# A change to a kernel

A Trainium2 kernel in Tile for eight cores. Each change is traced through the code before it is run; then its result is given, and at the end why.

## The inputs

From the reference program:

~~~python
kernel_name = 'mk_cond_resid_d4_seqx_r4_c06ce8'
~~~

The reference program's inputs, by name, type and shape, before any split over the cores:

~~~text
x: bfloat16 [32, 256, 256]
cond_1024: bfloat16 [32, 256]
L0_cond_W_z: bfloat16 [256, 256]
L0_cond_U_z: bfloat16 [256, 256]
L0_cond_C_z: bfloat16 [256, 256]
L0_cond_b_z: bfloat16 [256]
L0_cond_W_r: bfloat16 [256, 256]
L0_cond_U_r: bfloat16 [256, 256]
L0_cond_C_r: bfloat16 [256, 256]
L0_cond_b_r: bfloat16 [256]
L0_cond_W: bfloat16 [256, 256]
L0_cond_U: bfloat16 [256, 256]
L0_cond_C: bfloat16 [256, 256]
L0_cond_b: bfloat16 [256]
L1_cond_W: bfloat16 [256, 512]
L1_cond_b: bfloat16 [256]
L1_cond_alpha: bfloat16 [256]
L2_cond_W_f: bfloat16 [256, 256]
L2_cond_b_f: bfloat16 [256]
L2_cond_W_i: bfloat16 [256, 256]
L2_cond_b_i: bfloat16 [256]
L2_cond_W_h: bfloat16 [256, 256]
L2_cond_b_h: bfloat16 [256]
L3_cond_base_up: bfloat16 [256, 256]
L3_cond_base_down: bfloat16 [256, 256]
L3_cond_ln_gamma: bfloat16 [256]
L3_cond_ln_beta: bfloat16 [256]
L3_cond_W1: bfloat16 [256, 256]
L3_cond_bias1: bfloat16 [256]
L3_cond_W2: bfloat16 [256, 8192]
L3_cond_bias2: bfloat16 [8192]
~~~

## The kernel

This version passes the check below.

~~~python
from contextlib import ExitStack, nullcontext
from concourse import bass, mybir
from concourse.masks import make_identity
from concourse.replica_groups import CoreAddress, get_dma_mask_from_physical, logical_to_physical_core_id
AF = mybir.ActivationFunctionType
OP = mybir.AluOpType
BF = mybir.dt.bfloat16
F32 = mybir.dt.float32
NB, T, D = 4, 256, 256
EPS2 = 1e-8
LIMIT0, LIMIT1 = 512 * 2.0**-14, 512 * 2.0**-12
SWEEPS = 256
RSQRT2 = 0.7071067811865476
NBT, NFT = 28, 12
NL1 = 4
def input_shard_spec():
    s = ("core_a", "core_b", "hbm")
    return {"x": (s, None, None), "L3_cond_W2": (None, s), "L3_cond_bias2": (s,)}
def kernel(tc, ins, outs):
    nc = tc.nc
    out = outs[0]
    V, S, G, PE = nc.vector, nc.scalar, nc.gpsimd, nc.tensor
    with tc.sbuf_pool(name="wp", bufs=1) as wp, tc.sbuf_pool(name="st", bufs=1) as st, tc.sbuf_pool(
        name="tp", bufs=2
    ) as tp, tc.psum_pool(name="pp", bufs=7) as pp, tc.psum_pool(name="pa", bufs=1) as pa:
        def ps(dt=F32):
            return pp.tile([128, 512 if dt is F32 else 1024], dt, name="ps", tag="ps")
        def ps2():
            return ps()[:].rearrange("p (b t) -> p b t", b=2)
        def tmp(name):
            return tp.tile([128, 2, T], BF, name=name, tag="b", bufs=NBT)
        def tmpf(name):
            return tp.tile([128, 2, T], F32, name=name, tag="f", bufs=NFT)
        acts = []
        def act(*a, **k):
            acts.append(S.activation(*a, **k))
        def act_copy(o, i):
            acts.append(S.copy(o, i))
        def loadw(name, eng, cols=D):
            t = wp.tile([128, 2, cols], BF, name="w_" + name)
            eng.dma_start(out=t[:], in_=ins[name].rearrange("(k p) c -> p k c", p=128))
            return t
        S.preload_act_table_set("sigmoid_and_others")
        warm = wp.tile([128, 512], BF, name="warm")
        V.memset(warm[:], 0.0)
        scratch = ps()
        for _ in range(12):
            PE.matmul(scratch[:], warm[:, 0:128], warm[:], start=True, stop=True)
        ident = wp.tile([128, 128], BF, name="ident")
        make_identity(nc, ident[:])
        rowsA = wp.tile([8, D], BF, name="rowsA")
        rowsB = wp.tile([128, D], BF, name="rowsB")
        G.memset(rowsB[:], 0.0)
        xin = wp.tile([128, NB, 2, D], BF, name="xin")
        def load_row(dst, i, name, eng):
            eng.dma_start(out=dst[i : i + 1, :], in_=ins[name].rearrange("(o d) -> o d", o=1))
        condall = wp.tile([32, D], BF, name="condall")
        for b in range(0, NB, 2):
            nc.sync.dma_start(out=xin[:, b : b + 2], in_=ins["x"][b : b + 2].rearrange("b (h p) d -> p b h d", p=128))
        pid = nc.sync.partition_id()
        nc.sync.dma_start(out=rowsA[0:4, :], in_=ins["cond_1024"][bass.ds(pid * NB, NB), :])
        Wz = loadw("L0_cond_W_z", nc.scalar)
        for i, n in enumerate(("L0_cond_b_z", "L0_cond_b_r", "L0_cond_b")):
            load_row(rowsA, 4 + i, n, nc.gpsimd)
        Wh = loadw("L0_cond_W", nc.scalar)
        Cz = loadw("L0_cond_C_z", nc.sync)
        Ch = loadw("L0_cond_C", nc.scalar)
        Wr = loadw("L0_cond_W_r", nc.sync)
        Cr = loadw("L0_cond_C_r", nc.scalar)
        Uz = loadw("L0_cond_U_z", nc.sync)
        Uh = loadw("L0_cond_U", nc.scalar)
        Ur = loadw("L0_cond_U_r", nc.sync)
        nc.gpsimd.dma_start(out=condall[:], in_=ins["cond_1024"][:, :])
        vecs = ["L1_cond_b", "L1_cond_alpha", "L2_cond_b_f", "L2_cond_b_i", "L2_cond_b_h", "L3_cond_ln_gamma",
                "L3_cond_ln_beta", "L3_cond_bias1"]
        for i, n in enumerate(vecs):
            load_row(rowsB, i, n, nc.sync)
        W1 = loadw("L3_cond_W1", nc.sync)
        L1W = loadw("L1_cond_W", nc.sync, 512)
        bias2 = wp.tile([128, 8], BF, name="bias2")
        nc.sync.dma_start(out=bias2[:], in_=ins["L3_cond_bias2"].rearrange("(m r) -> m r", r=8))
        W2 = loadw("L3_cond_W2", nc.sync, 1024)
        BD = loadw("L3_cond_base_down", nc.sync)
        BU = loadw("L3_cond_base_up", nc.sync)
        L2W = [loadw("L2_cond_" + n, nc.sync) for n in ("W_f", "W_i", "W_h")]
        vecT = wp.tile([128, 2, 16], F32, name="vecT")
        condT = wp.tile([128, 2, 4], BF, name="condT")
        BZ, BR, BH, B1, AL, BFG, BI, BHH, GA, BE, BB1 = 4, 5, 6, 8, 9, 10, 11, 12, 13, 14, 15
        def vec(i, e):
            return vecT[:, e, i : i + 1]
        def vectors(rows, n, at):
            p = ps(BF)
            for e in range(2):
                PE.transpose(p[:, e * 8 : e * 8 + n], rows[0:n, e * 128 : (e + 1) * 128], ident[0:n, 0:n])
            pv = p[:, 0:16].rearrange("p (e n) -> p e n", e=2)
            V.tensor_copy(vecT[:, :, at : at + n], pv[:, :, 0:n])
            if at == 0:
                V.tensor_copy(condT[:], pv[:, :, 0:4])
        xT = wp.tile([128, NB, 2, T], BF, name="xT")
        def xtrans(b):
            p = ps(BF)
            for e in range(2):
                for h in range(2):
                    PE.transpose(p[:, e * 256 + h * 128 : e * 256 + (h + 1) * 128], xin[:, b, h, e * 128 : (e + 1) * 128], ident[:])
            V.tensor_copy(xT[:, b], p[:, 0:512].rearrange("p (e t) -> p e t", e=2))
        v0 = wp.tile([128, 3, 2, 4], F32, name="v0")
        def cond0(m):
            C, bi = ((Cz, BZ), (Cr, BR), (Ch, BH))[m]
            pv = ps()
            for e in range(2):
                for k in range(2):
                    PE.matmul(pv[:, e * 4 : e * 4 + 4], C[:, k, e * 128 : (e + 1) * 128], condT[:, k], start=k == 0, stop=k == 1)
            for e in range(2):
                V.tensor_scalar(v0[:, m, e, :], pv[:, e * 4 : e * 4 + 4], vec(bi, e), None, op0=OP.add)
        xtrans(0)
        vectors(rowsA, 7, 0)
        cond0(0)
        cond0(2)
        xtrans(1)
        cond0(1)
        xtrans(2)
        xtrans(3)
        E2 = range(2)
        hbuf = [[st.tile([128, 2, 258], BF, name=f"h0_{b}_{i}") for i in range(2)] for b in range(NB)]
        for b in range(NB):
            for i in range(2):
                G.memset(hbuf[b][i][:, :, 0:1], 0.0)
        proj = [[None] * 3 for _ in range(NB)]
        rcur = [None] * NB
        hcur = [None] * NB
        flag = wp.tile([128, 2, NB], F32, name="flag")
        def sttile(name, b):
            return st.tile([128, 2, T], BF, name=f"{name}_{b}", tag=f"{name}_{b}")
        def one_minus(z):
            omz = tmpf("omz")
            G.tensor_scalar(omz[:], z[:], -1.0, 1.0, op0=OP.mult, op1=OP.add)
            return omz
        def scan_stage(z, hh, omz, hn):
            zhh = tmp("zhh")
            V.tensor_tensor(zhh[:], z[:], hh[:], op=OP.mult)
            for e in E2:
                V.tensor_tensor_scan(hn[:, e, 1:257], omz[:, e], zhh[:, e], 0.0, op0=OP.mult, op1=OP.add)
        def l0_first(b):
            got = {}
            for m, W, fn in ((0, Wz, AF.Sigmoid), (2, Wh, AF.Tanh), (1, Wr, AF.Sigmoid)):
                p = ps2()
                for e in E2:
                    for k in range(2):
                        PE.matmul(p[:, e], W[:, k, e * 128 : (e + 1) * 128], xT[:, b, k], start=k == 0, stop=k == 1)
                a = proj[b][m] = sttile(f"proj{m}", b)
                if m == 0:
                    dst = tmp("z")
                else:
                    dst = sttile("r" if m == 1 else "hh", b)
                got[m] = dst
                if m == 1:
                    for e in E2:
                        act(a[:, e], p[:, e], AF.Identity, bias=v0[:, m, e, b : b + 1])
                else:
                    V.tensor_tensor(a[:], p, v0[:, m, :, b : b + 1].to_broadcast([128, 2, T]), op=OP.add)
                act(dst[:], a[:], fn)
                if m == 0:
                    omz = one_minus(dst)
                if m == 2:
                    scan_stage(got[0], dst, omz, hbuf[b][0])
            rcur[b], hcur[b] = got[1], got[2]
            yield
        def gate_mm(b, m, U, rhs):
            p = ps2()
            PE.matmul(p, ident[:], proj[b][m][:], start=True, stop=False)
            for e in E2:
                for k in range(2):
                    PE.matmul(p[:, e], U[:, k, e * 128 : (e + 1) * 128], rhs[:, k, 0:T], start=False, stop=e == 1 and k == 1)
            return p
        def l0_iter(b, it, kind, last=False):
            hp = hbuf[b][(it + 1) % 2]
            hn = hbuf[b][it % 2]
            if kind == "F":
                act(rcur[b][:], gate_mm(b, 1, Ur, hp), AF.Sigmoid)
                yield
            rh, z = tmp("rh"), tmp("z")
            if kind != "Z":
                V.tensor_tensor(rh[:], rcur[b][:], hp[:, :, 0:T], op=OP.mult)
            act(z[:], gate_mm(b, 0, Uz, hp), AF.Sigmoid)
            omz = one_minus(z)
            yield
            if kind != "Z":
                act(hcur[b][:], gate_mm(b, 2, Uh, rh), AF.Tanh)
                yield
            scan_stage(z, hcur[b], omz, hn)
            yield
            if last:
                d = tmp("dif")
                G.tensor_tensor(d[:], hn[:, :, 1:257], hp[:, :, 1:257], op=OP.subtract)
                act(d[:], d[:], AF.Square, accum_out=flag[:, 0, b : b + 1])
        L1T = wp.tile([128, 4, D], BF, name="L1T")
        BUT = wp.tile([128, 2, D], BF, name="BUT")
        L2T = wp.tile([128, 3, 2, D], BF, name="L2T")
        leakd = wp.tile([128, 2, 128], mybir.dt.float16, name="leakd")
        leak = wp.tile([128, 2], F32, name="leak")
        lk = wp.tile([128, 2, 2], F32, name="lk")
        def wtrans(dst, src, cbs):
            p = ps(BF)
            for i, cb in enumerate(cbs):
                for o in range(2):
                    PE.transpose(p[:, i * 256 + o * 128 : i * 256 + (o + 1) * 128], src[:, o, cb * 128 : (cb + 1) * 128], ident[:])
            act_copy(dst, p[:, 0 : 256 * len(cbs)].rearrange("p (c o) -> p c o", o=256))
        def prep1():
            vectors(rowsB, 8, 8)
            wtrans(L1T[:], L1W, range(4))
            for e in range(2):
                V.tensor_scalar(leak[:, e : e + 1], vec(AL, e), -1.0, 1.0, op0=OP.mult, op1=OP.add)
                G.tensor_scalar(leakd[:, e], ident[:], leak[:, e : e + 1], None, op0=OP.mult)
                V.tensor_scalar(lk[:, e, 0:1], vec(AL, e), 0.0, 2.0, op0=OP.max, op1=OP.min)
                V.tensor_scalar(lk[:, e, 0:1], lk[:, e, 0:1], -1.0, 1.0, op0=OP.mult, op1=OP.add)
                V.tensor_scalar(lk[:, e, 1:2], lk[:, e, 0:1], -1.0, None, op0=OP.mult)
        def prep2():
            for m in range(3):
                wtrans(L2T[:, m], L2W[m], range(2))
            wtrans(BUT[:], BU, range(2))
        WD = st.tile([128, NB, 2, D], BF, name="WD")
        WU = st.tile([128, NB, 2, D], BF, name="WU")
        ad = {}
        def adapters_1():
            c4 = wp.tile([32, D], F32, name="c4")
            s4 = wp.tile([32, 8], F32, name="s4")
            rows2 = wp.tile([32, D], BF, name="rows2")
            V.tensor_reduce(s4[:, 0:1], condall[:], axis=mybir.AxisListType.X, op=OP.add)
            V.tensor_scalar(s4[:, 1:2], s4[:, 0:1], 1.0 / D, None, op0=OP.mult)
            V.tensor_scalar(c4[:], condall[:], s4[:, 1:2], None, op0=OP.subtract)
            sq = wp.tile([32, D], F32, name="sq")
            V.tensor_tensor(sq[:], c4[:], c4[:], op=OP.mult)
            V.tensor_reduce(s4[:, 2:3], sq[:], axis=mybir.AxisListType.X, op=OP.add)
            V.tensor_scalar(s4[:, 3:4], s4[:, 2:3], 1.0 / D, 1e-5, op0=OP.mult, op1=OP.add)
            G.memset(s4[:, 4:5], -0.5)
            G.tensor_tensor(s4[:, 5:6], s4[:, 3:4], s4[:, 4:5], op=OP.pow)
            V.tensor_scalar(rows2[:], c4[:], s4[:, 5:6], None, op0=OP.mult)
            p = ps(BF)
            for e in range(2):
                PE.transpose(p[:, e * 32 : e * 32 + 32], rows2[:, e * 128 : (e + 1) * 128], ident[0:32, 0:32])
            cT = wp.tile([128, 2, 32], BF, name="cT")
            for e in range(2):
                V.tensor_scalar(cT[:, e], p[:, e * 32 : e * 32 + 32], vec(GA, e), vec(BE, e), op0=OP.mult, op1=OP.add)
            p = ps()
            u = wp.tile([128, 2, 32], F32, name="u")
            er = wp.tile([128, 2, 32], F32, name="er")
            hT = wp.tile([128, 2, 32], BF, name="hT")
            for e in range(2):
                for k in range(2):
                    PE.matmul(p[:, e * 32 : e * 32 + 32], W1[:, k, e * 128 : (e + 1) * 128], cT[:, k], start=k == 0, stop=k == 1)
                V.tensor_scalar(u[:, e], p[:, e * 32 : e * 32 + 32], vec(BB1, e), None, op0=OP.add)
            act(er[:], u[:], AF.Erf, scale=RSQRT2)
            V.scalar_tensor_tensor(hT[:], er[:], 1.0, u[:], op0=OP.add, op1=OP.mult)
            ad["hT"] = hT
        wt = wp.tile([128, 8, 32], BF, name="wt")
        def adapters_2(cc):
            p = pa.tile([128, 512], F32, name="pa")
            W2v = W2[:].rearrange("p k (m r) -> p k m r", r=8)
            for r in range(8):
                for k in range(2):
                    PE.matmul(p[:, r * 32 : r * 32 + 32], W2v[:, k, :, r], ad["hT"][:, k], start=k == 0, stop=k == 1)
            snd = wp.tile([128, 8, 32], BF, name="snd")
            V.scalar_tensor_tensor(
                snd[:].rearrange("p s (b r) -> p r (s b)", r=8),
                p[:, 0:256].rearrange("p (r c) -> p r c", r=8),
                0.5,
                bias2[:].unsqueeze(2).to_broadcast([128, 8, 32]),
                op0=OP.mult,
                op1=OP.add,
            )
            cc.remote_dma_broadcast_einops(wt[:], snd[:], remote_sem=cc.sems[0], rearrange="R P S F -> S P R F")
            cc.wait_inc(cc.sems[0], 16, acquire=[wt[:]])
        def adapters_3():
            p = ps(BF)
            for g in range(8):
                PE.transpose(p[0:32, g * 128 : (g + 1) * 128], wt[:, g], ident[:])
            fac = wp.tile([32, 4, D], BF, name="fac")
            V.tensor_copy(fac[:], p[0:32, :].rearrange("p (q d) -> p q d", q=4))
            mask = wp.tile([32, NB], F32, name="mask")
            V.tensor_reduce(mask[:], ident[0:32, 0:32].rearrange("p (b r) -> p b r", r=8), axis=mybir.AxisListType.X, op=OP.add)
            ad["fac"], ad["mask"] = fac, mask
        def adapters_4(b):
            fac, mask = ad["fac"], ad["mask"]
            lm = tp.tile([32, 2, D], BF, name="lm")
            V.tensor_scalar(lm[:], fac[:, 1:3], mask[:, b : b + 1], None, op0=OP.mult)
            p = ps2()
            for e in range(2):
                PE.matmul(p[:, e], lm[:, 1, e * 128 : (e + 1) * 128], fac[:, 3], start=True, stop=True)
            V.tensor_tensor(WD[:, b], p, BD[:], op=OP.add)
            p = ps2()
            for e in range(2):
                PE.matmul(p[:, e], lm[:, 0, e * 128 : (e + 1) * 128], fac[:, 0], start=True, stop=True)
            V.tensor_tensor(WU[:, b], p, BUT[:], op=OP.add)
        x1 = [None] * NB
        x2 = [None] * NB
        pz1 = [None] * NB
        slope = [None] * NB
        last_step = [None] * NB
        hb1 = [[st.tile([128, 2, 258], BF, name=f"h1_{b}_{i}") for i in range(2)] for b in range(NB)]
        def add_bias(p, i, e):
            PE.matmul(p[:, e], rowsB[:, e * 128 : (e + 1) * 128], ident[:, i - 8 : i - 7].to_broadcast([128, T]), start=True, stop=False)
        def set_slope(b, y):
            sl = slope[b] = sttile("sl", b)
            act(sl[:], y, AF.Square)
            for e in E2:
                G.tensor_scalar(sl[:, e], sl[:, e], lk[:, e, 1:2], lk[:, e, 0:1], op0=OP.mult, op1=OP.add)
        def newton(b, i, gx, new_slope, last):
            hp = hb1[b][i % 2]
            hn = hb1[b][(i + 1) % 2]
            p = ps2()
            PE.matmul(p, ident[:], gx[:], start=True, stop=False)
            for e in E2:
                PE.matmul(p[:, e], leakd[:, e], hp[:, e, 1:257], start=False, stop=e == 1)
            y = tmp("y")
            act(y[:], p, AF.Tanh)
            yield
            if new_slope:
                set_slope(b, y[:])
            rho = tmp("rho")
            V.tensor_tensor(rho[:], y[:], hp[:, :, 2:258], op=OP.subtract)
            yield
            de = tmp("de")
            for e in E2:
                V.tensor_tensor_scan(de[:, e], slope[b][:, e], rho[:, e], 0.0, op0=OP.mult, op1=OP.add)
            V.tensor_tensor(hn[:, :, 2:258], hp[:, :, 2:258], de[:], op=OP.add)
            if last:
                last_step[b] = de
            yield
        def l1_first(b, h0):
            x1[b] = sttile("r", b)
            V.tensor_tensor(x1[b][:], xT[:, b], h0[:, :, 1:257], op=OP.add)
            for i in range(2):
                G.tensor_copy(hb1[b][i][:, :, 1], condT[:, :, b])
            p = ps2()
            for e in E2:
                add_bias(p, B1, e)
                for k in range(2):
                    PE.matmul(p[:, e], L1T[:, 2 + k, e * 128 : (e + 1) * 128], x1[b][:, k], start=False, stop=k == 1)
            yield
            pz1[b] = sttile("proj2", b)
            g = tmp("g")
            act(g[:], p, AF.Sigmoid)
            act_copy(pz1[b][:], p)
            yield
            gx = tmp("gx")
            V.tensor_tensor(gx[:], g[:], x1[b][:], op=OP.mult)
            act(hb1[b][0][:, :, 2:258], gx[:], AF.Tanh)
            yield
            yield from newton(b, 0, gx, True, False)
        def l1_iter(b, i, kind, last):
            hp = hb1[b][i % 2]
            if kind == "P":
                set_slope(b, hp[:, :, 2:258])
            p = ps2()
            PE.matmul(p, ident[:], pz1[b][:], start=True, stop=False)
            for e in E2:
                for k in range(2):
                    PE.matmul(p[:, e], L1T[:, k, e * 128 : (e + 1) * 128], hp[:, k, 1:257], start=False, stop=e == 1 and k == 1)
            g = tmp("g")
            act(g[:], p, AF.Sigmoid)
            yield
            gx = tmp("gx")
            V.tensor_tensor(gx[:], g[:], x1[b][:], op=OP.mult)
            yield
            yield from newton(b, i, gx, kind == "N", last)
        x3 = [None] * NB
        zer = wp.tile([128, T], BF, name="zer")
        V.memset(zer[:], 0.0)
        epsb = wp.tile([128, 1], F32, name="epsb")
        V.memset(epsb[:], EPS2)
        tri = wp.tile([128, T], BF, name="tri")
        G.memset(tri[:], 1.0)
        G.affine_select(out=tri[:], in_=tri[:], compare_op=OP.is_ge, fill=0.0, base=0, pattern=[[1, T]], channel_multiplier=-1)
        l2s = {}
        order = {}
        def l2_gates(b, h1):
            x2[b] = sttile("proj0", b)
            V.tensor_tensor(x2[b][:], x1[b][:], h1[:, :, 2:258], op=OP.add)
            f, ig, sm = tmpf("fg"), tmpf("ig"), tmpf("sm")
            n = tmp("n")
            for m, dst, bi, fn in ((0, f, BFG, AF.Sigmoid), (1, ig, BI, AF.Sigmoid), (2, n, BHH, AF.Identity)):
                p = ps2()
                for e in E2:
                    add_bias(p, bi, e)
                    for k in range(2):
                        order["gates"] = PE.matmul(p[:, e], L2T[:, m, k, e * 128 : (e + 1) * 128], x2[b][:, k], start=False, stop=k == 1)
                with tc.issue_after(order["bar"].ins) if "bar" in order else nullcontext():
                    act(dst[:], p, fn)
                if m == 1:
                    G.tensor_tensor(sm[:], f[:], ig[:], op=OP.add)
            l2s[b] = (f, ig, n, sm)
        def l2_eps(b):
            f, ig, n, sm = l2s[b]
            t, fe = tmpf("t"), tmpf("fe")
            G.tensor_scalar(t[:], sm[:], EPS2, EPS2 * EPS2, op0=OP.mult, op1=OP.add)
            G.tensor_tensor(fe[:], f[:], t[:], op=OP.add)
            l2s[b] = (fe, ig, n, sm)
        def l2_ln(bs):
            with ExitStack() as stack:
                for i in acts[-24:]:
                    stack.enter_context(tc.issue_after(i.ins))
                pre = S.preload_act_table_set("natural_log_exp_and_others")
            with tc.issue_after(pre.ins):
                for b in bs:
                    ln = tmpf("ln")
                    act(ln[:], l2s[b][3][:], AF.Ln, bias=epsb[:])
                    l2_eps(b)
                    act(l2s[b][3][:], ln[:], AF.Exp, scale=-1.0)
            order["bar"] = acts[-1]
        def l2_scan(b):
            fn, ig, n, rc = l2s[b]
            V.tensor_tensor(fn[:], fn[:], rc[:], op=OP.mult)
            nw = tmp("nw")
            G.tensor_tensor(nw[:], ig[:], rc[:], op=OP.mult)
            V.tensor_tensor(nw[:], nw[:], n[:], op=OP.mult)
            sf, q = tmp("sf"), tmp("q")
            for e in E2:
                V.tensor_tensor_scan(sf[:, e, ::-1], fn[:, e, ::-1], zer[:], 1.0, op0=OP.mult, op1=OP.add)
            V.tensor_tensor(nw[:], nw[:], sf[:], op=OP.mult)
            p = ps(BF)
            for e in E2:
                for h in range(2):
                    PE.transpose(p[:, (e * 2 + h) * 128 : (e * 2 + h + 1) * 128], nw[:, e, h * 128 : (h + 1) * 128], ident[:])
            nwT = tp.tile([128, 2, 2, 128], BF, name="nwT", tag="b", bufs=NBT)
            act_copy(nwT[:], p[:, 0:512].rearrange("p (e h d) -> p e h d", e=2, h=2))
            yield
            for e in E2:
                V.tensor_tensor_scan(q[:, e], fn[:, e], zer[:], vec(b, e), op0=OP.mult, op1=OP.add)
            p = ps2()
            PE.matmul(p, ident[:], x2[b][:], start=True, stop=False)
            for e in E2:
                PE.matmul(p[:, e], nwT[:, e, 0], tri[:], start=False, stop=False)
                PE.matmul(p[:, e, 128:256], nwT[:, e, 1], tri[:, 0:128], start=False, stop=False)
            PE.matmul(p, ident[:], q[:], start=False, stop=True)
            x3[b] = sttile("proj1", b)
            act_copy(x3[b][:], p)
            yield
        yout = [st.tile([128, 2, D], BF, name=f"yout_{b}") for b in range(NB)]
        def l3(b):
            p = ps2()
            for e in E2:
                for k in range(2):
                    PE.matmul(p[:, e], WD[:, b, k, e * 128 : (e + 1) * 128], x3[b][:, k], start=k == 0, stop=k == 1)
            mid = tmp("mid")
            act(mid[:], p, AF.Gelu)
            yield
            p = ps2()
            for h in range(2):
                for k in range(2):
                    PE.matmul(p[:, h], mid[:, k, h::2], WU[:, b, k], start=k == 0, stop=False)
                for k in range(2):
                    PE.matmul(p[:, h, k * 128 : (k + 1) * 128], x3[b][:, k, h::2], ident[:], start=False, stop=k == 1)
            act_copy(yout[b][:], p)
            yield
        every = [wp.tile([128, 8, 2 * D], BF, name=f"every_{b}") for b in range(NB)]
        GROUPS = [list(range(8))]
        def gather(cc, bs):
            def store(r, b, src):
                nc.sync.dma_start(out=out[r * NB + b].rearrange("(p h) d -> p (h d)", h=2), in_=src)
            def mask_to_zero(arm, r):
                base = arm.logical - arm.logical % 8
                return get_dma_mask_from_physical(logical_to_physical_core_id(base + r), logical_to_physical_core_id(base))
            for arm in tc.SwitchCoreId([mybir.EngineType.Pool, mybir.EngineType.SP], n=128):
                me = arm.logical % 8
                if me:
                    dst = CoreAddress.from_physical(logical_to_physical_core_id(arm.logical - me))
                    for b in bs:
                        cc.remote_dma(
                            every[b][:, me],
                            yout[b][:].rearrange("p h d -> p (h d)"),
                            remote_sem=cc.sems[b],
                            pid=dst.pnc,
                            routing_id=dst.rid,
                            dma_engine_mask=mask_to_zero(arm, me),
                        )
                else:
                    if bs[0] == 0:
                        cc.wait_entry_barrier(synchronizes=[e[:] for e in every])
                    for b in bs:
                        store(0, b, yout[b][:].rearrange("p h d -> p (h d)"))
                        cc.wait_inc(cc.sems[b], sum(mask_to_zero(arm, r).bit_count() for r in range(1, 8)), acquire=[every[b][:]])
                        nc.sync.dma_start(
                            out=out.rearrange("(r b) (p h) d -> b p r (h d)", b=NB, h=2)[b][:, 1:8], in_=every[b][:, 1:8]
                        )
        fall = wp.tile([1, 8, 1], F32, name="fall")
        again = wp.tile([1, 1], mybir.dt.int32, name="again")
        mine = wp.tile([1, 1], F32, name="mine")
        def converged():
            ok = wp.tile([128, 2, NB], BF, name="ok")
            ones = wp.tile([128, 1], BF, name="ones")
            G.memset(ones[:], 1.0)
            for layer, limit in enumerate((LIMIT0, LIMIT1)):
                V.tensor_scalar(ok[:, layer], flag[:, layer], limit, None, op0=OP.is_le)
            p = ps()
            PE.matmul(p[0:1, 0:8], ones[:], ok[:].rearrange("p l b -> p (l b)"), start=True, stop=True)
            V.tensor_reduce(mine[:], p[0:1, 0:8], axis=mybir.AxisListType.X, op=OP.add)
        def agree(cc):
            least = wp.tile([1, 1], F32, name="least")
            cc.remote_dma_broadcast_einops(fall[:], mine[:], remote_sem=cc.sems[NB], repeat="R p f -> S p R f")
            cc.wait_inc(cc.sems[NB], 16, acquire=[fall[:]])
            V.tensor_reduce(least[:], fall[:], axis=mybir.AxisListType.XY, op=OP.min)
            V.tensor_scalar(again[:], least[:], 128.0 * 2 * NB, None, op0=OP.is_lt)
        def recurrent(b):
            yield from l0_first(b)
            for it, kind in enumerate("GFZF", 1):
                yield from l0_iter(b, it, kind, last=it == 4)
            yield from l1_first(b, hbuf[b][0])
            for i, kind in enumerate("NPC", 1):
                yield from l1_iter(b, i, kind, i == NL1 - 1)
            if b < 2:
                l2_gates(b, hb1[b][NL1 % 2])
                yield
        def lockstep(gens, offsets):
            live = list(zip(offsets, gens))
            tick = 0
            while live:
                live = [(o, c) for o, c in live if tick < o or next(c, "end") != "end"]
                tick += 1
                yield
        def tail(b):
            yield from l2_scan(b)
            yield from l3(b)
        def schedule():
            yield from lockstep([recurrent(b) for b in range(NB)], range(NB))
            for bs in ((0, 1), (2, 3)):
                for b in bs:
                    if b >= 2:
                        l2_gates(b, hb1[b][NL1 % 2])
                with tc.issue_after(order["bar"].ins) if "bar" in order else nullcontext():
                    l2_ln(bs)
            with tc.issue_after(order["gates"].ins):
                adapters_3()
                for b in range(NB):
                    adapters_4(b)
            yield
            for step, _ in enumerate(lockstep([tail(b) for b in range(NB)], range(NB))):
                if step >= 2 and step < 4:
                    for b in range(2 * (step - 2), 2 * (step - 2) + 2):
                        de = last_step[b]
                        act(de[:], de[:], AF.Square, accum_out=flag[:, 1, b : b + 1])
                if step == 5:
                    converged()
                yield
        ticks = enumerate(schedule())
        def advance(upto):
            for tick in range(advance.at, upto):
                bar = order.get("bar")
                with tc.issue_after(bar.ins) if bar is not None else nullcontext():
                    if next(ticks, None) is None:
                        return
                    if tick in at:
                        at[tick]()
            advance.at = upto
        advance.at = 0
        at = {1: prep1, 2: adapters_1, 24: prep2}
        advance(4)
        with tc.collective(replica_groups=GROUPS, shared_outs=[wt[:]], sems=1) as cc:
            adapters_2(cc)
        advance(10)
        with tc.collective(replica_groups=GROUPS, shared_outs=[e[:] for e in every] + [fall[:]], sems=NB + 1) as cc:
            advance(1000)
            agree(cc)
            gather(cc, range(NB))
        redo = nc.values_load(again[0:1, 0:1], min_val=0, max_val=1)
        with tc.If(redo != 0):
            order.clear()
            for b in range(NB):
                for _ in l0_first(b):
                    pass
            with tc.For_i(0, SWEEPS // 2):
                for it in (1, 2):
                    for _ in lockstep([l0_iter(b, it, "F") for b in range(NB)], range(NB)):
                        pass
            for _ in lockstep([l1_first(b, hbuf[b][0]) for b in range(NB)], range(NB)):
                pass
            with tc.For_i(0, SWEEPS // 2):
                for i in (1, 2):
                    for _ in lockstep([l1_iter(b, i, "N", False) for b in range(NB)], range(NB)):
                        pass
            acts.clear()
            for bs in ((0, 1), (2, 3)):
                for b in bs:
                    l2_gates(b, hb1[b][1])
                l2_ln(bs)
                for _ in lockstep([tail(b) for b in bs], bs):
                    pass
            with tc.collective(replica_groups=GROUPS, shared_outs=[e[:] for e in every], sems=NB) as cc:
                for b in range(NB):
                    cc.remote_dma_broadcast_einops(
                        every[b][:], yout[b][:].rearrange("p h d -> p (h d)"), remote_sem=cc.sems[b], repeat="R p f -> S p R f"
                    )
                for b in range(NB):
                    cc.wait_inc(cc.sems[b], 16, acquire=[every[b][:]])
            for b in range(NB):
                nc.sync.dma_start(out=out.rearrange("(r b) (p h) d -> b p r (h d)", b=NB, h=2)[b], in_=every[b][:])
~~~

## The check

Each version is built for the chip and then run in the instruction-level simulator with its race detector on. The run must end, and the outputs must be finite and agree with the reference within bounds. A version can fail by a data race, a semaphore race, a deadlock, NaN or inf, wrong values, a read of memory that it has not written, or a refusal by the build. The simulator fills memory that was never written with NaN and refuses most reads of bytes that still belong to an earlier tile. Tile gives a tile its slot at its first write; tiles of one tag take their slots in the order in which the code first writes them, while other ready work may be reordered; a deadlock over slots is found when the kernel is built.

## Change 1, to the kernel above

~~~diff
--- before.py
+++ after.py
@@ -507,9 +507,16 @@
             yield from l1_first(b, hbuf[b][0])
             for i, kind in enumerate("NPC", 1):
                 yield from l1_iter(b, i, kind, i == NL1 - 1)
-            if b < 2:
-                l2_gates(b, hb1[b][NL1 % 2])
-                yield
+            l2_gates(b, hb1[b][NL1 % 2])
+            yield
+            if b == 1:
+                adapters_3()
+                adapters_4(0)
+                adapters_4(1)
+            if b == 2:
+                adapters_4(2)
+                adapters_4(3)
+            yield
         def lockstep(gens, offsets):
             live = list(zip(offsets, gens))
             tick = 0
@@ -522,16 +529,7 @@
             yield from l3(b)
         def schedule():
             yield from lockstep([recurrent(b) for b in range(NB)], range(NB))
-            for bs in ((0, 1), (2, 3)):
-                for b in bs:
-                    if b >= 2:
-                        l2_gates(b, hb1[b][NL1 % 2])
-                with tc.issue_after(order["bar"].ins) if "bar" in order else nullcontext():
-                    l2_ln(bs)
-            with tc.issue_after(order["gates"].ins):
-                adapters_3()
-                for b in range(NB):
-                    adapters_4(b)
+            l2_ln(range(NB))
             yield
             for step, _ in enumerate(lockstep([tail(b) for b in range(NB)], range(NB))):
                 if step >= 2 and step < 4:
~~~

### Trace

1. The hunks, in order.
   - Hunk 1, `recurrent`: the guard `if b < 2:` on `l2_gates(b, hb1[b][NL1 % 2])` goes, so all four batches run it there. It touches tag "f" (fg, ig, sm), tag "b" (n), st tile `proj0`, and tag "ps".
   - Hunk 1, tail: `adapters_3()`, `adapters_4(0)` and `adapters_4(1)` run in batch 1's generator, and `adapters_4(2)` and `adapters_4(3)` in batch 2's. These touch `fac`, `mask`, `lm`, `WD`, `WU` and tag "ps". One yield is added per batch.
   - Hunk 2, `schedule`: the pairwise gates and `l2_ln` become one `l2_ln(range(NB))`. The `issue_after` blocks on `order["bar"]` and `order["gates"]` go.

2. Ticks of the new gates. Yields before `l2_gates` for one batch: `l0_first` gives 1, iterations G, F, Z, F give 3+4+2+4 = 13, `l1_first` gives 3+3 = 6, and three `l1_iter` give 5 each, 15. The sum is 35. With offsets 0..3 the gates fall at ticks 35, 36, 37, 38. `prep2` runs at tick 24 and writes `L2T` and `BUT`, so both have writers before their readers.

3. Are the adapters' inputs written first? Segment 36 of batch 1 is tick 37, and of batch 2 it is tick 38. `wt` is acquired by `cc.wait_inc(cc.sems[0], 16, acquire=[wt[:]])` in `adapters_2`, traced after `advance(4)`. `adapters_3` at tick 37 comes later in the trace and fills `ad["fac"]` and `ad["mask"]`; `adapters_4(2)` at tick 38 finds both names. `BD` is loaded at the start. The removed `issue_after(order["gates"].ins)` only ordered PE issue; the data dependencies on `wt` are tracked by the framework regardless. These reads are covered.

4. Names in the second hunk. `l2_ln` takes `bs` and only iterates over it, so a `range` is fine. `for i in acts[-24:]` reads existing activations, and `order["bar"] = acts[-1]` is set once. At ticks 35..38 `"bar"` is not yet in `order`, so `l2_gates` takes `nullcontext()`. No missing key: `order["gates"]` is no longer read at all.

5. Tag "f" is the pool that changes most. `tmpf` gives `tag="f", bufs=NFT`, and NFT is 12. Its users are `one_minus` (omz), `l2_gates` (fg, ig, sm), `l2_ln` (ln) and `l2_eps` (t, fe). When do the omz tiles end? Batch 3's last layer-0 scan is around tick 16, and layer 1 uses no "f" tile, so all omz slots can be released without help from layer 2. At tick 35 the pool can be empty.

6. Hand count of live "f" tiles through the gates.
   - Tick 35, batch 0: fg0, ig0, sm0 are written; 3 held.
   - Tick 36, batch 1: 6 held.
   - Tick 37, batch 2: 9 held.
   - Tick 38, batch 3: 12 held.
   Could any be released by then? fg is read by `G.tensor_tensor(sm[:], f[:], ig[:], op=OP.add)` and again by `G.tensor_tensor(fe[:], f[:], t[:], op=OP.add)` in `l2_eps`. ig is read again by `G.tensor_tensor(nw[:], ig[:], rc[:], op=OP.mult)` in `l2_scan`. sm is read by Ln and by t, rewritten by Exp, and read in `l2_scan` as rc. So none of the twelve has had its last access when gates end.

7. First trip of `l2_ln(range(4))`, b = 0: `ln = tmpf("ln")`, then `act(ln[:], l2s[b][3][:], AF.Ln, bias=epsb[:])` is the thirteenth first write on tag "f" counted from the gates. It needs a slot, and 12 of 12 are held. What would free one?
   - An fg slot: needs the fe add of its batch, which first needs slots for t and fe. Those are first-written after ln0.
   - An ig slot: needs `l2_scan` of its batch, whose rc is sm after Exp; Exp reads ln of that batch, and ln has no slot.
   - An sm slot: same, freed only by `l2_scan`, after Exp.
   Every release depends on ln0 or on a tile of the tag first-written after it.

8. Can reordering rescue it? Ready work of other kinds may move ahead, but t0, fe0, ln1 and the rest are of the same tag and come after ln0 in first-write order. Even out of order, t0 alone would need a thirteenth slot. `l2_scan(0)` starts with `V.tensor_tensor(fn[:], fn[:], rc[:], op=OP.mult)`, where fn is fe0, which does not exist yet. Nothing ready remains that releases an "f" slot.

9. Does the same count indict the earlier form? There the first pair holds 6 after its gates, and ln, t, fe for two batches add at most 6: 12. Then fe, ig, sm of batches 0 and 1 hold 6, and the second pair's gates make 12. ln2 would be the thirteenth, but now fe0 and sm0 (after Exp) already exist, so `l2_scan(0)` on Vector and GpSimd is ready: `fn*rc` and `ig*rc` release ig0 and sm0. The ACT-only edge from `issue_after(order["bar"].ins)` does not hold those two instructions. So that form has a way out, because the first pair's `l2_ln` finished before the second pair's gates took slots. The new order removes that way out.

10. Remaining places. Tag "b" (28 buffers): four `n` tiles stay live through `l2_ln`, and the loop temporaries end within layer 1; small against 28. `lm` has its own tag with two buffers, written and read inside `adapters_4`. Tag "ps" tiles are evacuated by `V.tensor_tensor` or `act` in the same step. The redo branch still calls `l2_gates` and `l2_ln` in pairs followed by that pair's `tail`: 6 + 6 = 12 at most, so it fits. The second collective's semaphores are not altered.

11. Weighing. The slot cycle on tag "f" is independent of timing: twelve tiles held, the thirteenth needed by the only work that could release any. It is expected to be found when slots are assigned at build, before any simulated value exists. No other fault was found ahead of it. The forecast is a deadlock over the slots of tag "f", at the first Ln of `l2_ln(range(NB))`.

Verdict before the run: it deadlocks (chance of passing: 3 in 100).

### Result

The version deadlocked.

~~~text
concourse.bass_interp.DeadlockException: Deadlock detected!
Tile ln_1549 (needed by I-1550, InstActivation from kernel.py::36) is waiting for a slot of tag 'f' of pool 'tp' (bufs=12); all of that tag's slots are held by fg_1351, fg_1394, fg_1464, fg_1519, ig_1352, ig_1395, ig_1465, ig_1520, sm_1353, sm_1396, sm_1466, sm_1521.
If the tiles on a line above must be live at the same time, raise bufs= for their tag or give some of them another tag.
Core 0, ins I-1553, InstTensorScalarPtr from kernel.py::395 deadlocked waiting for instruction I-1550, InstActivation from kernel.py::36 to start in instruction I-1553
Core 0, ins I-1554, InstTensorTensor from kernel.py::396 deadlocked waiting for instruction I-1553, InstTensorScalarPtr from kernel.py::395 to complete in instruction I-1554
Core 0, ins I-1555, InstActivation from kernel.py::36 deadlocked waiting for instruction I-1553, InstTensorScalarPtr from kernel.py::395 to complete in instruction I-1555
Core 0, ins I-1555, InstActivation from kernel.py::36 deadlocked waiting for instruction I-1550, InstActivation from kernel.py::36 to complete in instruction I-1555
Core 0, ins I-1557, InstActivation from kernel.py::36 deadlocked waiting for instruction I-1554, InstTensorTensor from kernel.py::396 to start in instruction I-1557
Core 0, ins I-1560, InstTensorScalarPtr from kernel.py::395 deadlocked waiting for instruction I-1557, InstActivation from kernel.py::36 to start in instruction I-1560
Core 0, ins I-1561, InstTensorTensor from kernel.py::396 deadlocked waiting for instruction I-1560, InstTensorScalarPtr from kernel.py::395 to complete in instruction I-1561
Core 0, ins I-1562, InstActivation from kernel.py::36 deadlocked waiting for instruction I-1557, InstActivation from kernel.py::36 to complete in instruction I-1562
Core 0, ins I-1562, InstActivation from kernel.py::36 deadlocked waiting for instruction I-1560, InstTensorScalarPtr from kernel.py::395 to complete in instruction I-1562
[cut]
~~~

## Trying a fix

Steps 6 and 7 found this: `ln_1549` waits on tag 'f', whose 12 slots the message lists as four `fg`, four `ig` and four `sm` tiles. A repair must supply three slots for batch 0's ln, t and fe; `NFT` does so without splitting the merged `l2_ln`.

~~~diff
--- before.py
+++ after.py
@@ -12,5 +12,5 @@
 SWEEPS = 256
 RSQRT2 = 0.7071067811865476
-NBT, NFT = 28, 12
+NBT, NFT = 28, 15
 NL1 = 4
 def input_shard_spec():
~~~

With 15 slots, ln0, t0 and fe0 fit beside the twelve held. The fe add then frees fg0 and t0, and Exp frees ln0, so each later batch finds three slots again. The cost is 3 x 2 KiB per partition: about 185 KiB counted by hand becomes about 191 KiB, below the roughly 208 KiB usable. The risk is a fault in the early adapters or in the slots of tag "b" that the deadlock hid; none was found. Chance of passing: 88 in 100.

The patched version passed the check.

The run confirms that 15 slots end the deadlock and that the added space fits; it was made in the simulator, not on a chip. The patch cures the fault and keeps the whole change, for 6 KiB more per partition. The hand totals of 185 and 191 KiB were not tested. "A repair must supply three slots" is too strong: two would do. The redo branch already fitted in 12.

## Why change 1 failed

By the check's text, a tile takes its slot at its first write and tiles of one tag are first written in code order; a slot frees only after its tile's last access. Before the change, the first pair's `l2_ln` came ahead of the second pair's gates, so `l2_scan(0)` had its inputs and could free slots for the second pair's `ln`. After it, the gates of all four batches fill the 12 slots of tag "f" before the first `ln`, and every access that would release one of them needs that `ln` or a tile of the tag first written after it.

On a chip. The build stops while the instructions are being ordered, so no program exists and nothing reaches a chip.

The trace in hindsight. The forecast was right. Steps 6 and 7 decided it, and step 8's answer about reordering agrees with I-1553 waiting for I-1550 to start. The message bears out the count of twelve held tiles, and the patched run shows that 15 slots are enough.

Step 1: "One yield is added per batch" is false. Batches 0 and 1 already had one after the gates and gain one; batches 2 and 3 gain two.

Step 4: that `order["bar"] = acts[-1]` is set once holds only for the main path; the redo branch calls `l2_ln` for two pairs and sets it twice more.

Step 10: "the loop temporaries end within layer 1" is false. `last_step[b] = de` keeps four tag "b" tiles until the Squares in the tail, so with the four `n` tiles eight of 28 stay live. Also "evacuated by `V.tensor_tensor` or `act`" is false for `adapters_3`, which uses `V.tensor_copy`, and "in the same step" is false for `l1_first`, which reads its "ps" tile after a yield. None of this touches the cause.

To carry over. When a change batches a stage over more items before its consumer starts, count per tag the tiles whose last access lies in the consumer or after it. Then add the tiles of that tag that the consumer must hold before its first release (here ln and t), and compare the sum with `bufs`.
